# A change to a kernel

A Trainium2 kernel in raw Bass. Each change is traced through the code before it is run; then its result is given, and at the end why.

## The inputs

From the reference program:

~~~python
kernel_name = 'mk_flamingo_gated_d1_seqx_r4_a6e964'
~~~

The reference program's inputs, by name, type and shape:

~~~text
x: float32 [4, 512, 512]
ctx_1024: float32 [4, 512, 256]
g_xattn: float32 [1]
g_ffn: float32 [1]
L0_xattn_Wq: float32 [128, 256]
L0_xattn_bq: float32 [128]
L0_xattn_Wk: float32 [128, 256]
L0_xattn_bk: float32 [128]
L0_ffn_wg_router: float32 [32, 512]
L0_ffn_w_gate: float32 [32, 512, 352]
L0_ffn_w_up: float32 [32, 512, 352]
L0_ffn_w_down: float32 [32, 352, 512]
L0_ffn_ws_gate: float32 [512, 704]
L0_ffn_ws_up: float32 [512, 704]
L0_ffn_ws_down: float32 [704, 512]
~~~

## The kernel

This version passes the check below. Parts that the changes do not touch are left out, as marked.

~~~python
from contextlib import ExitStack
import concourse.bass as bass
from concourse import mybir
F32 = mybir.dt.float32
F32R = mybir.dt.float32r
BF16 = mybir.dt.bfloat16
I32 = mybir.dt.int32
ALU = mybir.AluOpType
ACT = mybir.ActivationFunctionType
AX = mybir.AxisListType.X
P = 128
EPS = 1e-5
TOPK = 6
GATE, UP, DOWN = range(3)
def gated_attention_moe(nc, x, ctx_in, g_xattn, g_ffn, Wq, bq, Wk, bk, wg_router, w_gate, w_up, w_down,
                        ws_gate, ws_up, ws_down, out):
    B, L, D = x.shape
    CX = ctx_in.shape[2]
    E, _, F = w_gate.shape
    T = B * L
    NT = T // P
    LT = L // P
    KD = D // P
    KC = CX // P
    KF = -(-F // P)
    FR = F - (KF - 1) * P
    HALVES = ws_gate.shape[1] // F
    CAP = 2 * (T * TOPK // E)
    NBLK = CAP // P
    MAIN = 4
    NCOL = NBLK + 1
    OTHERS = T // P
    ZERO_ROW = T
    NV = 6
    SH = NT * HALVES
    assert HALVES == 2 and LT == 4 and KD == 4 and D == 512 and NBLK == 6 and SH == E and E % 2 == 0
    xn_dram = nc.dram_tensor("xn_rows", (T + P, D), F32, kind="Internal").ap()
# ... lines 38 to 40 left out
    with ExitStack() as stack:
        def sb(name, shape, dt=F32):
            return stack.enter_context(nc.sbuf_tensor(name, shape, dt))
        def sem(name):
            return stack.enter_context(nc.semaphore(name))
        bank = [stack.enter_context(nc.psum_tensor(f"bank{i}", [P, 512], F32)) for i in range(8)]
        x_sb = sb("x_sb", [P, NT, D])
# ... lines 48 to 53 left out
        ones_bf = sb("ones_bf", [P, P], BF16)
        before = sb("before", [P, P], BF16)
# ... lines 56 to 67 left out
        def stage_a_memory():
            inner = ExitStack()
            def sa(name, shape, dt=F32):
                return inner.enter_context(nc.sbuf_tensor(name, shape, dt))
# ... lines 72 to 91 left out
        def stage_b_memory():
            inner = ExitStack()
            def sa(name, shape, dt=F32):
                return inner.enter_context(nc.sbuf_tensor(name, shape, dt))
# ... lines 96 to 120 left out
        inner_a, A = stage_a_memory()
# ... lines 122 to 124 left out
        inner_b, S = stage_b_memory()
# ... lines 126 to 132 left out
        tanh_done = sem("tanh_done")
        tp_psum = sem("tp_psum")
        tp_hi = sem("tp_hi")
        tp_lo = sem("tp_lo")
        qk_psum = sem("qk_psum")
        qk_hi = sem("qk_hi")
        qk_lo = sem("qk_lo")
        stat_link = sem("stat_link")
# ... lines 141 to 154 left out
        logit_link = sem("logit_link")
        logit_done = sem("logit_done")
# ... lines 157 to 203 left out
        REST = NBLK - MAIN
        TURNS = ["ctx0", "ctx1", "xn0", "x0", "x1", "x2", "att0", "xn1", "att1", "att2", "xn2", "att3", "xn3", "x3"]
        BACK = [t for t in TURNS if t[:2] == "xn"]
        FRONT = [t for t in TURNS if t not in BACK]
        UNITS = 2 + len(FRONT) + (B - 1) * len(TURNS) + len(BACK)
        class Round:
            def __init__(self, f, b):
                self.f, self.b = f, b
                self.turns = TURNS if f is not None and b is not None else FRONT if b is None else BACK
                if b is None:
                    self.base = 2
                elif f is None:
                    self.base = UNITS - len(BACK)
                else:
                    self.base = 2 + len(FRONT) + b * len(TURNS)
            def unit(self, name):
                k = self.turns.index(name)
                return self.base + k, k % 2 + (0 if self.f is not None else 3)
            def logits(self, lt):
                if self.f is not None:
                    return bank[2 + lt % 2][:, 0:2 * E]
                return bank[5][:, 2 * E * (lt % 2):2 * E * (lt % 2 + 1)]
        def shared_piece(n, p):
            f0 = n * F
            if p == DOWN:
                return ws_down[f0:f0 + F, :]
            return (ws_gate, ws_up)[p][:, f0:f0 + F]
        def expert_piece(e, p):
            return (w_gate, w_up, w_down)[p][bass.ds(e, 1), :, :].rearrange("a d f -> (a d) f")
        def main_added(eng):
            eng.wait_ge(added[0], 16 * (E * MAIN // 2))
            eng.wait_ge(added[1], 16 * (E * MAIN // 2))
        def most_rows(eng):
            eng.wait_ge(most_ready, 1)
            return eng.value_load(S["most_i"][0:1, 0:1], min_val=0, max_val=T)
        def rest_of_expert(eng, e, four, three):
            with eng.If(eng.value_load(S["rows_i"][0:1, bass.ds(e, 1)], min_val=0, max_val=T) > (MAIN - 1) * P):
                four()
            with eng.Else():
                three()
        def pass_event(eng, event, before, n=1):
            eng.wait_ge(event, before)
            eng.sem_inc(event, n)
        def main_experts(eng, expert, last_tables):
            last_tables(0)
            expert(0, 0, 2, lambda: last_tables(1))
            last_tables(2)
            expert(1, 1, 2, lambda: last_tables(3))
            last_tables(4)
            with eng.Fori(1, E // 2 - 1) as i:
                expert(2 * i, 0, 2)
                expert(2 * i + 1, 1, 2)
            expert(E - 2, 0, 1)
            expert(E - 1, 1, 0)
        def wait_last_tables(eng):
            def last_tables(k):
                if k == 4:
                    eng.wait_ge(tab_done, E // 4)
            return last_tables
# ... lines 263 to 266 left out
        @block.sync
        def _(sp):
            def load_ctx(b):
                sp.dma_start(A["ctx_sb"][:], ctx_rows[bass.ds(b * L, L), :].rearrange("(t p) c -> p t c", p=P)
                             ).then_inc(ctx_loaded, 16)
            def load_x(b):
                sp.dma_start(x_sb[:, b * LT:(b + 1) * LT, :],
                             x_rows[b * L:(b + 1) * L, :].rearrange("(t p) d -> p t d", p=P)).then_inc(x_in[b], 16)
            def load_raw(src, p, n):
                if isinstance(n, int) and n == 0:
                    pass
                else:
                    sp.wait_ge(w_ready, 3 * n - 2 + p)
                if p < DOWN:
                    sp.dma_start(raw[p][:], src.rearrange("(c p) f -> p c f", p=P)).then_inc(raw_in[p], 16)
                else:
                    sp.dma_start(raw[p][:, 0:KF - 1, :],
                                 src[0:(KF - 1) * P, :].rearrange("(c p) d -> p c d", p=P)).then_inc(raw_in[p], 16)
                    sp.dma_start(raw[p][0:FR, KF - 1, :], src[(KF - 1) * P:F, :]).then_inc(raw_in[p], 16)
            sp.dma_start(A["wqk"][:, 0, :], Wq).then_inc(wqk_loaded, 16)
            sp.dma_start(A["wqk"][:, 1, :], Wk).then_inc(wqk_loaded, 16)
# ... lines 288 to 302 left out
            first = Round(0, None)
            sp.wait_ge(tp_psum, first.unit("ctx1")[0] + 1)
            load_ctx(1)
            for p in range(3):
                load_raw(shared_piece(1, p), p, 1)
            def store_xn(b):
                for lt in range(LT):
                    sp.wait_ge(xn_done, b * LT + lt + 1)
                    sp.dma_start(xn_dram[bass.ds((b * LT + lt) * P, P), :], A["xn"][lt % 2][:]
                                 ).then_inc(xn_stored[lt % 2], 16)
            def store_and_load(b, more):
                if more:
                    sp.wait_ge(tp_psum, Round(b + 1, b).unit("ctx1")[0] + 1)
                    load_ctx(b + 2)
                store_xn(b)
            with sp.Fori(0, B - 2) as b:
                store_and_load(b, True)
            store_xn(B - 2)
            store_xn(B - 1)
            for p in range(3):
                load_raw(expert_piece(0, p), p, 2)
            def store_shared(t):
                sp.wait_ge(shared_added, t + 1)
                sp.dma_start(out_rows[bass.ds(t * P, P), :],
                             x_sb[:, bass.ds(t, 1), :].rearrange("p a d -> p (a d)")).then_inc(shared_stored, 16)
            with sp.Fori(0, NT - 1) as t:
                store_shared(t)
            load_raw(expert_piece(1, GATE), GATE, 3)
# ... lines 331 to 338 left out
                def load_whole(e):
                    for p in range(2):
                        sp.dma_start(raw[p][:], expert_piece(e, p).rearrange("(c p) f -> p c f", p=P)
                                     ).then_inc(o_w_in, 16)
                    src = expert_piece(e, DOWN)
                    sp.dma_start(raw[DOWN][:, 0:KF - 1, :],
                                 src[0:(KF - 1) * P, :].rearrange("(c p) d -> p c d", p=P)).then_inc(o_w_in, 16)
                    sp.dma_start(raw[DOWN][0:FR, KF - 1, :], src[(KF - 1) * P:F, :]).then_inc(o_w_in, 16)
# ... lines 347 to 352 left out
        def _(pool):
            for q in range(2):
                pool.memset(A["xn"][q][:], 0.0).then_inc(consts_done, 1)
            pool.memset(ident[:], 0.0).then_inc(consts_done, 1)
            pool.memset(ones_bf[:], 1.0).then_inc(consts_done, 1)
            pool.memset(A["minus_half"][:], -0.5).then_inc(consts_done, 1)
            pool.wait_ge(consts_done, 5)
# ... lines 360 to 399 left out
            def free_xg(X):
                pool.wait_ge(xT_psum, X - 1)
            def load_xg(X, par):
                pool.dma_start(S["xg"][par][:], xn_dram[bass.ds(X * P, P), :]).then_inc(xg_in[par], 16)
            pool.wait_ge(tp_lo, UNITS - len(BACK))
            for q in range(2):
                pool.wait_ge(xn_stored[q], 16 * 2)
                load_xg(q, q)
            for lt in range(LT):
                inv_std((B - 1) * (1 + LT) + 1 + lt, LT + lt, 1)
            pool.wait_ge(tp_lo, UNITS)
            for q in range(2):
                pool.wait_ge(xn_stored[q], 16 * (1 + NT // 2))
# ... lines 413 to 417 left out
            def index(r, k, e, j):
                pool.tensor_copy(S["add_idx"][k][:], S["add_tab"][:, bass.ds(e * NBLK + j, 1)])
                pool.tensor_copy(S["idx"][k][:], S["row_tab"][:, bass.ds(e * NBLK + j, 1)]).then_inc(idx_done, 1)
            def gather(r, k):
                pool.wait_ge(idx_done, r + 1)
                free_xg(NT + r)
                pool.nop(nofuse=True)
                pool.indirect_dma_start(out=S["xg"][k % 2][:], out_offset=None, in_=xn_dram,
                                        in_offset=bass.IndirectOffsetOnAxis(ap=S["idx"][k][:], axis=0)
                                        ).then_inc(xg_in[k % 2], 16)
            def load_block(e, q, j):
                index(MAIN * e + j, MAIN * q + j, e, j)
                gather(MAIN * e + j, MAIN * q + j)
            def scatter(e, q, j):
                k = MAIN * q + j
                pool.wait_ge(y_scaled, MAIN * e + j + 1)
                if isinstance(e, int) and e == 0 and j == 0:
                    pool.wait_ge(shared_stored, 16 * NT)
                else:
                    block_added(e, j - 1)
                pool.nop(nofuse=True)
                pool.indirect_dma_start(out=out_rows, in_=S["ys"][k % 2][:], in_offset=None,
                                        out_offset=bass.IndirectOffsetOnAxis(ap=S["add_idx"][k][:], axis=0),
                                        compute_op=ALU.add).then_inc(added[k % 2], 16)
            def block_added(e, j):
                pool.wait_ge(added[j % 2], 16 * ((MAIN // 2) * e + (j + 2) // 2))
            def pass_transfer(k, event):
                pool.nop(nofuse=True)
                pool.dma_start(S["unused"][0:1, k:k + 1], xn_dram[T:T + 1, 0:1]).then_inc(event, 16)
            def pool_expert(e, q, left, beside=lambda: None):
                def nxt(j):
                    if left:
                        load_block(e + 1, 1 - q, j)
                beside()
                def four():
                    load_block(e, q, 3)
                    scatter(e, q, 0)
                    for j in range(3):
                        nxt(j)
                        scatter(e, q, j + 1)
                def three():
                    pass_event(pool, idx_done, MAIN * e + 3)
                    pool.wait_ge(xg_in[1], 16 * (NT // 2 + (MAIN // 2) * e + 1))
                    pass_transfer(0, xg_in[1])
                    for j in range(3):
                        nxt(j)
                        scatter(e, q, j)
                    block_added(e, 2)
                    pass_transfer(1, added[1])
# ... lines 467 to 474 left out
            with pool.If(most_rows(pool) > MAIN * P):
                with pool.Fori(0, E) as e:
                    for j in range(REST):
# ... lines 478 to 488 left out
                        pool.indirect_dma_start(out=out_rows, in_=o_y[:], in_offset=None,
                                                out_offset=bass.IndirectOffsetOnAxis(ap=S["add_idx"][0][:], axis=0),
                                                compute_op=ALU.add).then_inc(o_added, 16)
                        pool.wait_ge(o_added, 16 * (q + 1))
        @block.scalar
        def _(act):
            def round_unit(u, par, dst, cols=512, shape=None):
                act.wait_ge(tp_psum, u + 1)
                src = bank[par][:, 0:cols]
                act.activation(dst, src if shape is None else shape(src), ACT.Copy).then_inc(tp_hi, 1)
            chunks = lambda v: v.rearrange("p (c t) -> p c t", t=P)
            round_unit(0, 0, A["wqkT"][0][:].rearrange("p a c d -> p (a c) d"), shape=chunks)
            round_unit(1, 1, A["routT"][:, :, 0, :], KD * E, lambda v: v.rearrange("p (c e) -> p c e", e=E))
            def weight_hi(n, slot, p, after_gu=None, after_down=None):
                act.wait_ge(raw_in[p], 16 * (n + 1) if p < DOWN else 32 * (n + 1))
                if p < DOWN and after_gu is not None:
                    act.wait_ge(gu_done, after_gu)
# ... lines 506 to 514 left out
            def do_silu(g):
                act.wait_ge(gu_done, g + 1)
                if not (isinstance(g, int) and g == 0):
                    act.wait_ge(h_done, g)
                act.activation(S["silu"][:], bank[1][:, 0:F], ACT.Silu).then_inc(silu_done, 1)
            def xT_hi_part(X, par):
                act.wait_ge(xT_psum, X + 1)
                act.activation(S["xT"][0][par][:], chunks(bank[0][:]), ACT.Copy).then_inc(xT_hi, 1)
            def act_round(f, b, n):
                R = Round(f, b)
                def turned(name, dst, shape=chunks):
                    if name in R.turns:
                        round_unit(*R.unit(name), dst, shape=shape)
                def ctx_hi(c):
                    turned(f"ctx{c}", A["ctxT"][0][:, c, :], None)
                def qk_hi_part(j):
                    if f is None:
                        return
                    act.wait_ge(qk_psum, 2 * f + j + 1)
                    act.activation(A["qkT"][0][:, j, :], bank[2 + j][:], ACT.Identity, bias=A["b_qk"][:, j:j + 1]
                                   ).then_inc(qk_hi, 1)
                def norm_x(lt):
                    if f is None:
                        return
                    act.wait_ge(rstd_done, (1 + LT) * f - (LT if not isinstance(f, int) or f else 0) + 1)
                    act.activation(A["xl"][:, lt, :], x_sb[:, bass.ds(f * LT + lt, 1), :].rearrange("p a d -> p (a d)"),
                                   ACT.Identity, bias=A["shift"][:, lt:lt + 1], scale=A["rstd"][:, lt:lt + 1]
                                   ).then_inc(xl_done, 1)
                def soft(mt):
                    if f is None:
                        return
                    act.wait_ge(max_done, f * LT + mt + 1)
                    if mt >= 2:
                        act.wait_ge(tp_psum, R.unit(f"att{mt - 2}")[0] + 1)
                    act.activation(A["prob"][mt % 2][:], bank[4 + mt % 2][:], ACT.Exp,
                                   bias=A["neg_max"][:, mt:mt + 1], accum_out=A["psum_row"][:, mt:mt + 1]
                                   ).then_inc(exp_done, 1)
                def norm_prob(mt):
                    if f is None:
                        return
                    act.wait_ge(recip_done, f * LT + mt + 1)
                    act.activation(A["prob"][mt % 2][:], A["prob"][mt % 2][:], ACT.Copy,
                                   scale=A["r_row"][:, mt:mt + 1]).then_inc(prob_done, 1)
                def norm_x2(lt):
                    if b is None:
                        return
                    act.wait_ge(rstd_done, b * (1 + LT) + 3 + lt - (1 if f is None else 0))
                    act.wait_ge(xn_stored[lt % 2], 16 * (1 + (LT // 2) * b + lt // 2))
                    act.activation(A["xn"][lt % 2][:], x_sb[:, bass.ds(b * LT + lt, 1), :].rearrange("p a d -> p (a d)"),
                                   ACT.Identity, bias=A["shift"][:, LT + lt:LT + lt + 1],
                                   scale=A["rstd"][:, LT + lt:LT + lt + 1]).then_inc(xn_done, 1)
                def route_exp(lt):
                    if b is None:
                        return
                    tile = b * LT + lt
                    act.wait_ge(top_done, tile + 1)
                    act.activation(expd[:, bass.ds(tile, 1), :].rearrange("p a e -> p (a e)"), A["logit"][:, lt, :],
                                   ACT.Exp, bias=A["neg_top"][:, lt:lt + 1], accum_out=denom[:, bass.ds(tile, 1)]
                                   ).then_inc(rexp_done, 1)
                def xn_hi(lt):
                    turned(f"xn{lt}", A["xnT"][0][lt % 2][:])
                def x_hi(lt):
                    turned(f"x{lt}", A["xlT"][0][:, lt, :, :])
                def att_hi(mt):
                    turned(f"att{mt}", A["attT"][0][:, :, mt * P:(mt + 1) * P])
                def weights(p):
                    if n is not None:
                        weight_hi(n, n, p)
# ... lines 583 to 623 left out
            act.wait_ge(small_loaded, 16 * 4)
            act.activation(tanh_g[:], g_raw[:], ACT.Tanh).then_inc(tanh_done, 1)
            act_round(0, None, 0)
            with act.Fori(0, B - 1) as b:
                act_round(b + 1, b, None)
            act_round(None, B - 1, 1)
            def hT_hi_part(g):
                act.wait_ge(hT_psum, g + 1)
                src = chunks(bank[3][:, 0:KF * P])
                act.activation(S["hT"][0][:, 0:KF - 1, :], src[:, 0:KF - 1, :], ACT.Copy).then_inc(hT_hi, 1)
                act.activation(S["hT"][0][0:FR, KF - 1, :], src[0:FR, KF - 1, :], ACT.Copy).then_inc(hT_hi, 1)
            def scale_y(e, j):
                act.wait_ge(down_done, SH + MAIN * e + j + 1)
                if not (isinstance(e, int) and e == 0 and j < 2):
                    act.wait_ge(added[j % 2], 16 * ((MAIN // 2) * e + j // 2))
                act.activation(S["ys"][j % 2][:], bank[4][:], ACT.Copy,
                               scale=S["w_tab"][:, bass.ds(e * NBLK + j, 1)]).then_inc(y_scaled, 1)
            act.wait_ge(tp_lo, UNITS)
            act.wait_ge(logit_psum, NT)
            def act_shared(i, last):
                for j in range(4):
                    g = 4 * i + j
                    if not (isinstance(i, int) and i == 0 and j == 0):
                        do_silu(g)
                    if j % 2 == 1:
                        xT_hi_part(2 * i + j // 2 + 1, (j // 2 + 1) % 2)
                    if last and j >= 2:
                        weight_hi(2, 0, j - 2, after_gu=SH - 1)
                    hT_hi_part(g)
                    if last and j == 3:
                        weight_hi(2, 0, DOWN, after_down=SH - 1)
# ... lines 655 to 661 left out
                def silu(e, j):
                    do_silu(SH + MAIN * e + j)
                def x_hi(e, j):
                    xT_hi_part(NT + MAIN * e + j, j % 2)
                def h_hi(e, j):
                    hT_hi_part(SH + MAIN * e + j)
                def weights(p):
                    if left:
                        weight_hi(e + 3, 1 - q, p, after_gu=SH + MAIN * e, after_down=SH + MAIN * e)
                def next_step_0():
                    if left:
                        h_hi(e + 1, 0)
                    if left == 2:
                        weight_hi(e + 4, q, 0, after_gu=SH + MAIN * (e + 1))
# ... lines 676 to 721 left out
            with act.If(most_rows(act) > MAIN * P):
                with act.Fori(0, E) as e:
                    for j in range(REST):
# ... lines 725 to 734 left out
                        act.activation(o_y[:], bank[4][:], ACT.Copy,
                                       scale=S["w_tab"][:, bass.ds(e * NBLK + MAIN + j, 1)]).then_inc(o_scaled, 1)
                act.wait_ge(o_scaled, REST * E)
        @block.vector
        def _(dve):
            chunks = lambda v: v.rearrange("p (c t) -> p c t", t=P)
            def rest_unit(u, par, hi, lo, cols=512, shape=None):
                dve.wait_ge(tp_hi, u + 1)
                src = bank[par][:, 0:cols]
                dve.tensor_tensor(lo, src if shape is None else shape(src), hi, ALU.subtract).then_inc(tp_lo, 1)
            rest_unit(0, 0, A["wqkT"][0][:].rearrange("p a c d -> p (a c) d"),
                      A["wqkT"][1][:].rearrange("p a c d -> p (a c) d"), shape=chunks)
            rest_unit(1, 1, A["routT"][:, :, 0, :], A["routT"][:, :, 1, :], KD * E,
                      lambda v: v.rearrange("p (c e) -> p c e", e=E))
            def weight_lo(n, slot, p):
                if p < DOWN:
                    dve.wait_ge(w_hi_done, 4 * n + p + 1)
                    dve.tensor_tensor(w_lo[slot][p][:], raw[p][:], w_hi[slot][p][:], ALU.subtract
                                      ).then_inc(w_ready, 1)
                else:
                    dve.wait_ge(w_hi_done, 4 * n + 4)
                    dve.tensor_tensor(w_lo[slot][p][:, 0:KF - 1, :], raw[p][:, 0:KF - 1, :],
                                      w_hi[slot][p][:, 0:KF - 1, :], ALU.subtract)
                    dve.tensor_tensor(w_lo[slot][p][0:FR, KF - 1, :], raw[p][0:FR, KF - 1, :],
                                      w_hi[slot][p][0:FR, KF - 1, :], ALU.subtract).then_inc(w_ready, 1)
            def make_h(g):
                dve.wait_ge(silu_done, g + 1)
                if not (isinstance(g, int) and g == 0):
                    dve.wait_ge(hT_psum, g)
                dve.tensor_tensor(S["h"][:], bank[2][:, 0:F], S["silu"][:], ALU.mult).then_inc(h_done, 1)
            def xT_lo_part(X, par):
                dve.wait_ge(xT_hi, X + 1)
                dve.tensor_tensor(S["xT"][1][par][:], chunks(bank[0][:]), S["xT"][0][par][:], ALU.subtract
                                  ).then_inc(xT_lo, 1)
            def dve_round(f, b, n):
                R = Round(f, b)
                def turned(name, hi, lo, shape=chunks):
                    if name in R.turns:
                        rest_unit(*R.unit(name), hi, lo, shape=shape)
                def ctx_lo(c):
                    turned(f"ctx{c}", A["ctxT"][0][:, c, :], A["ctxT"][1][:, c, :], None)
                def xn_lo(lt):
                    turned(f"xn{lt}", A["xnT"][0][lt % 2][:], A["xnT"][1][lt % 2][:])
                def x_lo(lt):
                    turned(f"x{lt}", A["xlT"][0][:, lt, :, :], A["xlT"][1][:, lt, :, :])
                def att_lo(mt):
                    turned(f"att{mt}", A["attT"][0][:, :, mt * P:(mt + 1) * P], A["attT"][1][:, :, mt * P:(mt + 1) * P])
                stats_before = (LT * f + LT * f - LT if not isinstance(f, int) or f else 0) if f is not None else None
                def stats_x():
                    if f is None:
                        return
                    for lt in range(LT):
                        dve.bn_stats(A["stats"][:, lt, :],
                                     x_sb[:, bass.ds(f * LT + lt, 1), :].rearrange("p a d -> p (a d)")
                                     ).then_inc(stat_link, 1)
                    dve.wait_ge(stat_link, stats_before + LT)
                    dve.nop(nofuse=True)
                    for lt in range(LT):
                        ins = dve.bn_aggr(A["mv"][:, lt, :], A["stats"][:, lt, :])
                    ins.then_inc(stats_done, 1)
                def qk_lo_part(j):
                    if f is None:
                        return
                    dve.wait_ge(qk_hi, 2 * f + j + 1)
                    dve.scalar_tensor_tensor(A["qkT"][1][:, j, :], bank[2 + j][:], A["b_qk"][:, j:j + 1],
                                             A["qkT"][0][:, j, :].bitcast(F32), ALU.add, ALU.subtract).then_inc(qk_lo, 1)
                def row_max(mt):
                    if f is None:
                        return
                    dve.wait_ge(energy_done, f * LT + mt + 1)
                    dve.tensor_reduce(A["neg_max"][:, mt:mt + 1], bank[4 + mt % 2][:], AX, ALU.max, negate=True
                                      ).then_inc(max_done, 1)
                def recip(mt):
                    if f is None:
                        return
                    dve.wait_ge(exp_done, f * LT + mt + 1)
                    dve.reciprocal(A["r_row"][:, mt:mt + 1], A["psum_row"][:, mt:mt + 1]).then_inc(recip_done, 1)
                def add_attended(lt):
                    if b is None:
                        return
                    tile = b * LT + lt
                    row = x_sb[:, bass.ds(tile, 1), :].rearrange("p a d -> p (a d)")
                    dve.wait_ge(attend_done, tile + 1)
                    dve.scalar_tensor_tensor(row, bank[6 + lt % 2][:], tanh_g[:, 0:1], row, ALU.mult, ALU.add
                                             ).then_inc(x2_done, 1)
                    dve.wait_ge(x2_done, tile + 1)
                    dve.nop(nofuse=True)
                    dve.bn_stats(A["stats"][:, LT + lt, :], row).then_inc(stat_link, 1)
                    dve.wait_ge(stat_link, LT * (b + 2) + LT * b + lt + 1 if f is not None else LT * B + LT * b + lt + 1)
                    dve.nop(nofuse=True)
                    dve.bn_aggr(A["mv"][:, LT + lt, :], A["stats"][:, LT + lt, :]).then_inc(stats_done, 1)
                def best(lt):
                    if b is None:
                        return
                    dve.wait_ge(logit_psum, b * LT + lt + 1)
                    ps = R.logits(lt)
                    dve.tensor_copy(A["logit_lo"][:], ps[:, E:2 * E]).then_inc(logit_link, 1)
                    dve.wait_ge(logit_link, b * LT + lt + 1)
                    dve.tensor_tensor(A["logit"][:, lt, :], ps[:, 0:E], A["logit_lo"][:], ALU.add).then_inc(logit_done, 1)
                    dve.wait_ge(logit_done, b * LT + lt + 1)
                    dve.nop(nofuse=True)
                    dve.max(A["top8"][:, lt, :], A["logit"][:, lt, :]).then_inc(top_link, 1)
                    dve.wait_ge(top_link, b * LT + lt + 1)
                    dve.nop(nofuse=True)
                    dve.max_index(A["top_at"][:, lt, :], A["top8"][:, lt, :], A["logit"][:, lt, :]
                                  ).then_inc(index_done, 1)
                    dve.tensor_scalar(A["neg_top"][:, lt:lt + 1], A["top8"][:, lt, 0:1], -1.0, None, ALU.mult
                                      ).then_inc(top_done, 1)
                def keep_top():
                    if b is None:
                        return
                    dve.wait_ge(index_done, (b + 1) * LT)
                    dve.tensor_copy(top_f[:, bass.ds(b * LT, LT), :], A["top_at"][:]).then_inc(top_kept, 1)
                def weights(p):
                    if n is not None:
                        weight_lo(n, n, p)
# ... lines 851 to 887 left out
                xn_lo(2)
                att_lo(3)
                best(2)
                xn_lo(3)
                x_lo(3)
                best(3)
                keep_top()
            dve.wait_ge(x_in[0], 16)
            dve_round(0, None, 0)
            for q in range(1, B):
                dve.wait_ge(x_in[q], 16)
            with dve.Fori(0, B - 1) as b:
                dve_round(b + 1, b, None)
            dve_round(None, B - 1, 1)
            step = [0]
            def link(ins):
                step[0] += 1
                ins.then_inc(route, 1)
                dve.wait_ge(route, step[0])
# ... lines 907 to 911 left out
            def hT_lo_part(g):
                dve.wait_ge(hT_hi, 2 * g + 2)
                src = chunks(bank[3][:, 0:KF * P])
                dve.tensor_tensor(S["hT"][1][:, 0:KF - 1, :], src[:, 0:KF - 1, :], S["hT"][0][:, 0:KF - 1, :],
                                  ALU.subtract)
                dve.tensor_tensor(S["hT"][1][0:FR, KF - 1, :], src[0:FR, KF - 1, :], S["hT"][0][0:FR, KF - 1, :],
                                  ALU.subtract).then_inc(hT_lo, 1)
            def add_shared(t):
                dve.wait_ge(down_done, 2 * t + 2)
                row = x_sb[:, bass.ds(t, 1), :].rearrange("p a d -> p (a d)")
                dve.scalar_tensor_tensor(row, bank[4][:], tanh_g[:, 1:2], row, ALU.mult, ALU.add
                                         ).then_inc(shared_added, 1)
# ... lines 924 to 940 left out
            def finish_tables(i):
# ... lines 942 to 956 left out
                dve.wait_ge(tab_link, 6 * i + 2)
                dve.tensor_tensor(S["u2"][:], S["u1"][:], tab[:, :, 5, 0:NBLK], ALU.add).then_inc(tab_link, 1)
                dve.wait_ge(tab_link, 6 * i + 4)
                dve.tensor_tensor(S["v2"][:], row, S["v1"][:], ALU.subtract).then_inc(tab_link, 1)
                flat = lambda v: v[:].rearrange("p e a -> p (e a)")
                cols = bass.ds(4 * NBLK * i, 4 * NBLK)
# ... lines 963 to 970 left out
            def mark_chosen(ks):
                iota_all = iota_e[:].rearrange("p (a e) -> p a e", a=1).to_broadcast([P, NT, E])
                for k in ks:
                    at_k = top_f[:, :, k:k + 1].to_broadcast([P, NT, E])
                    link(dve.tensor_tensor(S["mask" if k == 0 else "hit"][:], iota_all, at_k, ALU.is_equal))
                    if k:
                        link(dve.tensor_tensor(S["mask"][:], S["mask"][:], S["hit"][:], ALU.add))
                if TOPK - 1 in ks:
                    dve.tensor_copy(S["mask_bf"][:], S["mask"][:]).then_inc(mask_ready, 1)
            def weigh():
                link(dve.reciprocal(S["rz"][:], denom[:]))
                link(dve.tensor_tensor(S["score"][:], expd[:], over_e(S["rz"]), ALU.mult))
                link(dve.tensor_tensor(S["score"][:], S["score"][:], S["mask"][:], ALU.mult))
                link(dve.tensor_reduce(S["tsum"][:], S["score"][:], AX, ALU.add))
                link(dve.tensor_scalar(S["tsum"][:], S["tsum"][:], 1e-20, None, ALU.add))
                link(dve.reciprocal(S["trec"][:], S["tsum"][:]))
                link(dve.tensor_tensor(S["score"][:], S["score"][:], over_e(S["trec"]), ALU.mult))
            def split_weights():
                for part in range(3):
                    link(dve.tensor_copy(S["w3"][:, :, :, part], S["score"][:]))
                    if part < 2:
                        link(dve.tensor_tensor(S["score"][:], S["score"][:], S["w3"][:, :, :, part], ALU.subtract))
# ... lines 993 to 1040 left out
            def dve_last_tables(k):
                if k == 0:
                    finish_tables(E // 4 - 2)
                if k < 4:
                    table_values(E - 4 + k, k % 2, False)
                else:
                    finish_tables(E // 4 - 1)
            dve.wait_ge(most_ready, 1)
            def dve_expert(e, q, left, beside=lambda: None):
                def h(e, j):
                    make_h(SH + MAIN * e + j)
                def x_lo(e, j):
                    xT_lo_part(NT + MAIN * e + j, j % 2)
                def h_lo(e, j):
                    hT_lo_part(SH + MAIN * e + j)
                def weights(p):
                    if left:
                        weight_lo(e + 3, 1 - q, p)
                def next_step_0():
                    if left:
                        h_lo(e + 1, 0)
                    if left == 2:
                        weight_lo(e + 4, q, 0)
# ... lines 1064 to 1109 left out
        def _(pe):
            def product(ps, lhs, rhs, start, stop):
                pe.matmul(ps, lhs[0], rhs[0], start=start, stop=False)
                pe.matmul(ps, lhs[0], rhs[1], start=False, stop=False)
                return pe.matmul(ps, lhs[1], rhs[0], start=False, stop=stop)
            def unit_free(u):
                pe.wait_ge(tp_lo, u - 1)
            pe.wait_ge(consts_done, 6)
            pe.wait_ge(wqk_loaded, 16 * 3)
            for a in range(2):
                for c in range(KC):
                    ins = pe.transpose(bank[0][:, (a * KC + c) * P:(a * KC + c + 1) * P],
                                       A["wqk"][:, a, c * P:(c + 1) * P], ident[:])
            ins.then_inc(tp_psum, 1)
            for c in range(KD):
                ins = pe.transpose(bank[1][:, c * E:(c + 1) * E], A["rout"][:, c * P:(c + 1) * P], ident[0:E, 0:E])
            ins.then_inc(tp_psum, 1)
            def turn_x(X, par, count):
                pe.wait_ge(xg_in[par], 16 * count)
                if not (isinstance(X, int) and X == 0):
                    pe.wait_ge(xT_lo, X)
                for c in range(KD):
                    ins = pe.transpose(bank[0][:, c * P:(c + 1) * P], S["xg"][par][:, c * P:(c + 1) * P], ident[:])
                ins.then_inc(xT_psum, 1)
            def gate_up(n, slot, X, par):
                pe.wait_ge(xT_lo, X + 1)
                pe.wait_ge(w_ready, 3 * n + 2)
                for c in range(KD):
                    for s, parts in ((0, (w_hi, w_lo)), (1, (w_hi,))):
                        for w in parts:
                            for q in range(2):
                                first = c == 0 and s == 0 and w is w_hi
                                ins = pe.matmul(bank[1 + q][:, 0:F], S["xT"][s][par][:, c, :], w[slot][q][:, c, :],
                                                start=first, stop=c == KD - 1 and s == 1)
                ins.then_inc(gu_done, 1)
            def pe_round(f, b):
                R = Round(f, b)
                def turn(name, parts):
                    u, par = R.unit(name)
                    unit_free(u)
                    for k, part in enumerate(parts):
                        ins = pe.transpose(bank[par][:, k * P:(k + 1) * P], part, ident[:])
                    ins.then_inc(tp_psum, 1)
                def turn_ctx(c):
                    if f is None:
                        return
                    pe.wait_ge(ctx_loaded, 16 * (f + 1))
                    turn(f"ctx{c}", [A["ctx_sb"][:, t, c * P:(c + 1) * P] for t in range(LT)])
                def queries_keys():
                    if f is None:
                        return
                    pe.wait_ge(tp_lo, R.unit("ctx1")[0] + 1)
                    for a in range(2):
                        for c in range(KC):
                            ins = product(bank[2 + a][:], [A["wqkT"][s][:, a, c, :] for s in range(2)],
                                          [A["ctxT"][s][:, c, :] for s in range(2)], c == 0, c == KC - 1)
                        ins.then_inc(qk_psum, 1)
                def turn_x_rows(lt):
                    if f is None:
                        return
                    pe.wait_ge(xl_done, f * LT + lt + 1)
                    turn(f"x{lt}", [A["xl"][:, lt, c * P:(c + 1) * P] for c in range(KD)])
                def energy(mt):
                    if f is None:
                        return
                    if mt >= 2:
                        pe.wait_ge(exp_done, f * LT + mt - 1)
                    pe.wait_ge(qk_lo, 2 * f + 2)
                    product(bank[4 + mt % 2][:], [A["qkT"][s][:, 0, mt * P:(mt + 1) * P] for s in range(2)],
                            [A["qkT"][s][:, 1, :] for s in range(2)], True, True).then_inc(energy_done, 1)
                def turn_prob(mt):
                    if f is None:
                        return
                    pe.wait_ge(prob_done, f * LT + mt + 1)
                    turn(f"att{mt}", [A["prob"][mt % 2][:, c * P:(c + 1) * P] for c in range(KD)])
                def attend(lt):
                    if b is None:
                        return
                    if lt >= 2:
                        pe.wait_ge(x2_done, b * LT + lt - 1)
                    pe.wait_ge(tp_lo, R.base)
                    for c in range(KD):
                        ins = product(bank[6 + lt % 2][:], [A["xlT"][s][:, lt, c, :] for s in range(2)],
                                      [A["attT"][s][:, c, :] for s in range(2)], c == 0, c == KD - 1)
                    ins.then_inc(attend_done, 1)
                def turn_xn(lt):
                    if b is None:
                        return
                    pe.wait_ge(xn_done, b * LT + lt + 1)
                    if f is None and lt == 0:
                        pe.wait_ge(logit_done, b * LT)
                    turn(f"xn{lt}", [A["xn"][lt % 2][:, c * P:(c + 1) * P] for c in range(KD)])
                def logits(lt):
                    if b is None:
                        return
                    pe.wait_ge(tp_lo, R.unit(f"xn{lt}")[0] + 1)
                    if lt >= 2:
                        pe.wait_ge(logit_done, b * LT + lt - 1)
                    ps, rout = R.logits(lt), A["routT"]
                    for c in range(KD):
                        pe.matmul(ps[:, 0:2 * E], A["xnT"][0][lt % 2][:, c, :],
                                  rout[:, c, :, :].rearrange("p s e -> p (s e)"), start=c == 0, stop=True,
                                  skip_group_check=True)
                    for c in range(KD):
                        ins = pe.matmul(ps[:, 0:E], A["xnT"][1][lt % 2][:, c, :], rout[:, c, 0, :], start=False,
                                        stop=True, skip_group_check=True)
                    ins.then_inc(logit_psum, 1)
                turn_ctx(0)
                turn_ctx(1)
                attend(0)
                queries_keys()
                attend(1)
                if f is None:
# ... lines 1223 to 1254 left out
            def turn_h(g):
                pe.wait_ge(h_done, g + 1)
                if not (isinstance(g, int) and g == 0):
                    pe.wait_ge(hT_lo, g)
                for c in range(KF):
                    n = P if c < KF - 1 else FR
                    ins = pe.transpose(bank[3][0:n, c * P:(c + 1) * P], S["h"][:, c * P:c * P + n], ident[:])
                ins.then_inc(hT_psum, 1)
            def down(g, n, slot, start, stop):
                pe.wait_ge(hT_lo, g + 1)
                pe.wait_ge(w_ready, 3 * n + 3)
                for c in range(KF):
                    k = P if c < KF - 1 else FR
                    ins = product(bank[4][:], [S["hT"][s][0:k, c, :] for s in range(2)],
                                  [w[slot][DOWN][0:k, c, :] for w in (w_hi, w_lo)],
                                  start and c == 0, stop and c == KF - 1)
                ins.then_inc(down_done, 1)
            def fill_table(i, j, first=False):
                pe.wait_ge(vals_done, 4 * i + j + 1)
                if j == 0 and not first:
                    pe.wait_ge(tab_copied, i)
                W = NV * NCOL
                for t in range(NT):
                    ins = pe.matmul(bank[5][:, j * W:(j + 1) * W], S["onehot"][j % 2][:, t, :],
                                    S["vals"][j % 2][:, t, :, :].rearrange("p v a -> p (v a)"),
                                    start=t == 0, stop=t == NT - 1)
                ins.then_inc(tab_psum, 1)
            def rank_rows():
                pe.wait_ge(mask_ready, 1)
                pe.wait_ge(x2_done, NT)
                flat = S["mask_bf"][:].rearrange("p t e -> p (t e)")
                pe.matmul(bank[6][:], before[:], flat, start=True, stop=True)
                for d in range(1, NT):
                    pe.matmul(bank[6][:, d * E:], ones_bf[:], flat[:, 0:(NT - d) * E], start=False, stop=True,
                              skip_group_check=True)
                for t in range(NT):
                    ins = pe.matmul(bank[7][:, 0:E], ones_bf[:], flat[:, t * E:(t + 1) * E], start=t == 0, stop=t == NT - 1)
                ins.then_inc(ranked, 1)
            def pe_shared(i, first=False, second=False):
                for j in range(4):
                    g = 4 * i + j
                    half, t = j % 2, 2 * i + j // 2
                    if first and j == 0:
                        pe.wait_ge(tp_lo, UNITS)
                    if not (first and j < 2):
                        gate_up(half, half, t, (j // 2) % 2)
                    if half:
                        par = (j // 2 + 1) % 2
                        turn_x(t + 1, par, i + 1 + (j // 2 + 1) // 2)
                        if not (first and j == 1):
                            pe.wait_ge(shared_added, t)
                        down(g - 1, 0, 0, True, False)
                    elif not (first and j == 0):
                        down(g - 1, 1, 1, False, True)
                    turn_h(g)
                    if first:
                        if j == 2:
                            rank_rows()
                    elif j:
                        fill_table(i - 1, j - 1, second)
                    elif not second:
                        fill_table(i - 2, 3)
# ... lines 1317 to 1320 left out
            def pe_last_tables(k):
                i = E // 4 - 1
                if k == 0:
                    fill_table(i - 1, 3)
                else:
                    fill_table(i, k - 1)
            def pe_expert(e, q, left, beside=lambda: None):
                def gu(e, j, q):
                    gate_up(2 + e, q, NT + MAIN * e + j, j % 2)
                def x(e, j):
                    turn_x(NT + MAIN * e + j, j % 2, NT // 2 + (MAIN // 2) * e + 1 + j // 2)
                def dn(j):
                    if isinstance(e, int) and e == 0 and j == 0:
                        pe.wait_ge(shared_added, NT)
                    else:
                        pe.wait_ge(y_scaled, MAIN * e + j)
                    down(SH + MAIN * e + j, 2 + e, q, True, True)
                def h(e, j):
                    turn_h(SH + MAIN * e + j)
# ... lines 1340 to 1412 left out
_INS = ['x', 'ctx_1024', 'g_xattn', 'g_ffn', 'L0_xattn_Wq', 'L0_xattn_bq', 'L0_xattn_Wk', 'L0_xattn_bk',
        'L0_ffn_wg_router', 'L0_ffn_w_gate', 'L0_ffn_w_up', 'L0_ffn_w_down', 'L0_ffn_ws_gate', 'L0_ffn_ws_up',
        'L0_ffn_ws_down']
_OUT = ((4, 512, 512), 'float32')
def kernel(**inputs):
# ... lines 1418 to 1423 left out
    for name in _INS:
        a = _np.ascontiguousarray(inputs[name])
        arrays[f"in_{name}"] = a
        args.append(nc.dram_tensor(f"in_{name}", a.shape, _mybir.dt.from_np(a.dtype), kind="ExternalInput").ap())
    shape, dtype = _OUT
    out = nc.dram_tensor("out_0", shape, _mybir.dt.from_np(_np.dtype(dtype)), kind="ExternalOutput").ap()
# ... lines 1430 to 1433 left out
~~~

## The check

Each version is built for the chip and then run in the instruction-level simulator with its race detector on. The run must end, and the outputs must be finite and agree with the reference within bounds. A version can fail by a data race, a semaphore race, a deadlock, NaN or inf, wrong values, a read of memory that it has not written, or a refusal by the build. The simulator fills memory that was never written with NaN and refuses most reads of bytes that still belong to an earlier tile. The race detector takes semaphore waits and drains, with what follows from them, as order. Queue order serves between TensorE's matmuls and transposes, except in the row-tile case below; on another engine it does not order a compute instruction's write after an earlier compute instruction's read, whatever the distance. It also counts as data races, when nothing orders them, two engines on one PSUM bank and 32-partition quadrant, reads included; two matmuls from different row tiles of one tiling mode into one bank and quadrant; and two Pool instructions in which different Q7 cores both read or both write the same 16 partitions, the cores being counted from each operand's start partition. A wait on an engine's compute instruction covers its earlier compute instructions. Most reads of SBUF or PSUM bytes last written under another tensor's name are refused, padding included.

## Change 1, to the kernel above

~~~diff
--- before.py
+++ after.py
@@ -273,9 +273,7 @@
                 sp.dma_start(x_sb[:, b * LT:(b + 1) * LT, :],
                              x_rows[b * L:(b + 1) * L, :].rearrange("(t p) d -> p t d", p=P)).then_inc(x_in[b], 16)
             def load_raw(src, p, n):
-                if isinstance(n, int) and n == 0:
-                    pass
-                else:
+                if not (isinstance(n, int) and n == 0):
                     sp.wait_ge(w_ready, 3 * n - 2 + p)
                 if p < DOWN:
                     sp.dma_start(raw[p][:], src.rearrange("(c p) f -> p c f", p=P)).then_inc(raw_in[p], 16)
@@ -310,13 +308,10 @@
                     sp.wait_ge(xn_done, b * LT + lt + 1)
                     sp.dma_start(xn_dram[bass.ds((b * LT + lt) * P, P), :], A["xn"][lt % 2][:]
                                  ).then_inc(xn_stored[lt % 2], 16)
-            def store_and_load(b, more):
-                if more:
-                    sp.wait_ge(tp_psum, Round(b + 1, b).unit("ctx1")[0] + 1)
-                    load_ctx(b + 2)
+            with sp.Fori(0, B - 2) as b:
+                sp.wait_ge(tp_psum, Round(b + 1, b).unit("ctx1")[0] + 1)
+                load_ctx(b + 2)
                 store_xn(b)
-            with sp.Fori(0, B - 2) as b:
-                store_and_load(b, True)
             store_xn(B - 2)
             store_xn(B - 1)
             for p in range(3):
@@ -537,7 +532,8 @@
                     if f is None:
                         return
                     act.wait_ge(rstd_done, (1 + LT) * f - (LT if not isinstance(f, int) or f else 0) + 1)
-                    act.activation(A["xl"][:, lt, :], x_sb[:, bass.ds(f * LT + lt, 1), :].rearrange("p a d -> p (a d)"),
+                    act.activation(A["xl"][:, lt, :],
+                                   x_sb[:, bass.ds(f * LT + lt, 1), :].rearrange("p a d -> p (a d)"),
                                    ACT.Identity, bias=A["shift"][:, lt:lt + 1], scale=A["rstd"][:, lt:lt + 1]
                                    ).then_inc(xl_done, 1)
                 def soft(mt):
@@ -560,7 +556,8 @@
                         return
                     act.wait_ge(rstd_done, b * (1 + LT) + 3 + lt - (1 if f is None else 0))
                     act.wait_ge(xn_stored[lt % 2], 16 * (1 + (LT // 2) * b + lt // 2))
-                    act.activation(A["xn"][lt % 2][:], x_sb[:, bass.ds(b * LT + lt, 1), :].rearrange("p a d -> p (a d)"),
+                    act.activation(A["xn"][lt % 2][:],
+                                   x_sb[:, bass.ds(b * LT + lt, 1), :].rearrange("p a d -> p (a d)"),
                                    ACT.Identity, bias=A["shift"][:, LT + lt:LT + lt + 1],
                                    scale=A["rstd"][:, LT + lt:LT + lt + 1]).then_inc(xn_done, 1)
                 def route_exp(lt):
@@ -797,7 +794,8 @@
                         return
                     dve.wait_ge(qk_hi, 2 * f + j + 1)
                     dve.scalar_tensor_tensor(A["qkT"][1][:, j, :], bank[2 + j][:], A["b_qk"][:, j:j + 1],
-                                             A["qkT"][0][:, j, :].bitcast(F32), ALU.add, ALU.subtract).then_inc(qk_lo, 1)
+                                             A["qkT"][0][:, j, :].bitcast(F32), ALU.add, ALU.subtract
+                                             ).then_inc(qk_lo, 1)
                 def row_max(mt):
                     if f is None:
                         return
@@ -820,7 +818,8 @@
                     dve.wait_ge(x2_done, tile + 1)
                     dve.nop(nofuse=True)
                     dve.bn_stats(A["stats"][:, LT + lt, :], row).then_inc(stat_link, 1)
-                    dve.wait_ge(stat_link, LT * (b + 2) + LT * b + lt + 1 if f is not None else LT * B + LT * b + lt + 1)
+                    fronts = LT * (b + 2) if f is not None else LT * B
+                    dve.wait_ge(stat_link, fronts + LT * b + lt + 1)
                     dve.nop(nofuse=True)
                     dve.bn_aggr(A["mv"][:, LT + lt, :], A["stats"][:, LT + lt, :]).then_inc(stats_done, 1)
                 def best(lt):
@@ -830,7 +829,8 @@
                     ps = R.logits(lt)
                     dve.tensor_copy(A["logit_lo"][:], ps[:, E:2 * E]).then_inc(logit_link, 1)
                     dve.wait_ge(logit_link, b * LT + lt + 1)
-                    dve.tensor_tensor(A["logit"][:, lt, :], ps[:, 0:E], A["logit_lo"][:], ALU.add).then_inc(logit_done, 1)
+                    dve.tensor_tensor(A["logit"][:, lt, :], ps[:, 0:E], A["logit_lo"][:], ALU.add
+                                      ).then_inc(logit_done, 1)
                     dve.wait_ge(logit_done, b * LT + lt + 1)
                     dve.nop(nofuse=True)
                     dve.max(A["top8"][:, lt, :], A["logit"][:, lt, :]).then_inc(top_link, 1)
@@ -894,6 +894,7 @@
                 keep_top()
             dve.wait_ge(x_in[0], 16)
             dve_round(0, None, 0)
+            dve.wait_ge(tanh_done, 1)
             for q in range(1, B):
                 dve.wait_ge(x_in[q], 16)
             with dve.Fori(0, B - 1) as b:
@@ -1202,7 +1203,7 @@
                 def logits(lt):
                     if b is None:
                         return
-                    pe.wait_ge(tp_lo, R.unit(f"xn{lt}")[0] + 1)
+                    pe.wait_ge(tp_hi, R.unit(f"xn{lt}")[0] + 1)
                     if lt >= 2:
                         pe.wait_ge(logit_done, b * LT + lt - 1)
                     ps, rout = R.logits(lt), A["routT"]
@@ -1210,6 +1211,7 @@
                         pe.matmul(ps[:, 0:2 * E], A["xnT"][0][lt % 2][:, c, :],
                                   rout[:, c, :, :].rearrange("p s e -> p (s e)"), start=c == 0, stop=True,
                                   skip_group_check=True)
+                    pe.wait_ge(tp_lo, R.unit(f"xn{lt}")[0] + 1)
                     for c in range(KD):
                         ins = pe.matmul(ps[:, 0:E], A["xnT"][1][lt % 2][:, c, :], rout[:, c, 0, :], start=False,
                                         stop=True, skip_group_check=True)
@@ -1288,7 +1290,8 @@
                     pe.matmul(bank[6][:, d * E:], ones_bf[:], flat[:, 0:(NT - d) * E], start=False, stop=True,
                               skip_group_check=True)
                 for t in range(NT):
-                    ins = pe.matmul(bank[7][:, 0:E], ones_bf[:], flat[:, t * E:(t + 1) * E], start=t == 0, stop=t == NT - 1)
+                    ins = pe.matmul(bank[7][:, 0:E], ones_bf[:], flat[:, t * E:(t + 1) * E],
+                                    start=t == 0, stop=t == NT - 1)
                 ins.then_inc(ranked, 1)
             def pe_shared(i, first=False, second=False):
                 for j in range(4):
~~~

### Trace

1. Inventory of the hunks, in order.
 - `load_raw`: `if/pass/else` becomes `if not`; touches the `w_ready` wait.
 - `store_and_load` is inlined in the `sp.Fori`; touches `tp_psum`, `ctx_loaded`, `xn_stored`.
 - `norm_x`, `norm_x2`, `qk_lo_part`, the `logit_done` add: line breaks.
 - `add_attended`: the `stat_link` target is computed through `fronts`.
 - Vector: `dve.wait_ge(tanh_done, 1)` is added after `dve_round(0, None, 0)`.
 - `logits`: the first wait moves from `tp_lo` to `tp_hi`; the `tp_lo` wait moves between the two matmul loops. Touches `xnT`, banks 2, 3 and 5.
 - `rank_rows`: a line break.

2. `load_raw`. For n the int 0 no wait is issued; for any other n, `sp.wait_ge(w_ready, 3 * n - 2 + p)`. The truth table is unchanged.

3. Sync loop. `store_and_load(b, True)` always took the `more` branch: the wait, then `load_ctx(b + 2)`, then `store_xn(b)`. The inlined body has the same three in the same order, for b = 0 and 1 when B = 4. The following `store_xn(B - 2)` and `store_xn(B - 1)` stay. No wait was lost.

4. `fronts`. With f set it is LT*(b+2), otherwise LT*B. For b=0, lt=0: 8+0+1 = 9. For the last round, b=3, lt=3: 16+12+4 = 32. Both equal the old expression. `b` may be a loop variable, and the sums and multiplications on it are of the same kind as before.

5. `tanh_done`. Could the added wait hang? The increment is ACT's `act.activation(tanh_g[:], g_raw[:], ACT.Tanh).then_inc(tanh_done, 1)`, issued ahead of `act_round(0, None, 0)` behind only `small_loaded` and earlier work. The `tanh_g` scalar is first used by Vector in `add_attended`, which returns when b is None, so round 0 does not use it. The increment does not depend on anything Vector does after round 0. A single increment meets it. No hang and no semaphore race.

6. `logits`, operands first. The first loop reads `A["xnT"][0][lt % 2]` and `routT`. `xnT[0]` is written by ACT in `round_unit`, which increments `tp_hi`; units increment in order, so `tp_hi >= unit+1` covers that write. `routT` both parts came at unit 1 with the low part from Vector; the last-round and middle-round `unit_free` waits, tp_lo >= u-1 with u at least 14, are long past unit 1. The second loop reads `xnT[1]`, written by Vector's `rest_unit` with `tp_lo`; the moved wait stands ahead of that loop. Data into the PE array is therefore ready in both loops. Vector reading `xnT[0]` beside the PE reading it is two reads of SBUF, which is harmless.

7. Accumulation. The first loop's start is at c == 0; a semaphore wait between two matmul loops does not alter flags, and the second loop runs with start=False over columns 0:E, whose bits the first loop set. The result is the same if no other matmul clears those bits meanwhile.

8. Now what the old first wait ordered besides data. `tp_lo` is incremented by Vector, so waiting for xn{lt}'s low part also covered every earlier Vector instruction. `tp_hi` covers earlier ACT instructions instead. Which Vector reads of the logits banks lose their order?
 Middle rounds: `logits` uses bank[2 + lt % 2]. For lt=2 bank 2 was last read by `best(0)`; the wait `logit_done >= b*LT + 1` covers it. For lt=3, bank 3, `logit_done >= b*LT + 2` covers `best(1)`. For lt=0 and 1 the earlier readers are `qk_hi_part` and `qk_lo_part`; `energy` waits `qk_lo >= 2*f + 2`, but the PE's position of energy against logits is left out, so that one stays open.

9. Last round, f None, b = 3. `logits` returns `bank[5][:, 2 * E * (lt % 2):2 * E * (lt % 2 + 1)]`. NT = 16 and SH = E give E = 32, so even lt take columns 0:64 and odd lt columns 64:128 of the same bank 5, all 128 partitions. The Trainium skill's PSUM page states that two engines on one bank and quadrant collide at disjoint columns too. So `logits(3)` must be ordered after `best(2)`'s reads, and the columns do not separate them.

10. Counts for lt = 3. UNITS = 2+10+3*14+4 = 58, so the last base is 54 and xn3 is unit 57.
 - Old: `tp_lo >= 58`. The printed tail of `dve_round` is `xn_lo(2)`, `att_lo(3)`, `best(2)`, `xn_lo(3)`, `x_lo(3)`, `best(3)`, `keep_top()`. `att_lo(3)` and `x_lo(3)` are not in BACK. So `best(2)`, which reads bank 5 in its `tensor_copy` and `tensor_tensor`, stands ahead of the increment to 58, and the old wait closed the pair.
 - New: `tp_hi >= 58`, then `logit_done >= 12 + 3 - 1 = 14`. Fourteen `logit_done` increments mean `best(1)` of this round has read, not `best(2)`, which makes 15. The `tp_lo >= 58` wait now comes after four matmuls have written bank 5.

11. Does another path cover `best(2)`? `turn("xn3")` has `unit_free(57)`: `tp_lo >= 56`, which is xn1's low part, ahead of `best(2)`. `xn_done >= 16` comes from `norm_x2(3)`, whose printed waits are `rstd_done` and `xn_stored`, neither fed by `best`. ACT's `xn_hi(3)` waits on `tp_psum` for unit 57 only. The one possible cover is ACT's `route_exp(2)`, which waits `top_done >= 15` and so follows `best(2)`; it would cover only if issued ahead of `xn_hi(3)` (or `norm_x2(3)`). ACT's order in `act_round` is left out, so this is not settled by a printed line.

12. Without that cover the schedule is: `logits(2)` raises `logit_psum` to 15; Vector begins `best(2)`, reading bank 5; the PE, with `tp_hi` at 58, writes bank 5 columns 64:128. PE write against Vector read, same bank and quadrants. The same question holds for `logits(1)` against `best(0)`: lt=1 has no `logit_done` wait at all, and only the old `tp_lo` wait could order it, as far as printed lines show.

13. Weighing. Every other hunk is equivalent or an added safe wait. The operands of the early matmuls are ready, so values and hangs are not at risk. The moved wait also carried the bank 5 order in the last round, and the remaining `logit_done` wait is one tile too old for a bank shared by consecutive tiles. The forecast is a PSUM bank conflict between `logits` and `best` in the last round, tempered by the unseen place of `route_exp`.

Verdict before the run: it fails with a data race (chance of passing: 14 in 100).

### Result

The version failed with a data race.

~~~text
PsumBankConflict: PSUM bank conflict (core 0): PE WRITE(bank5) and the earlier DVE READ(bank5) both use PSUM bank 5, partitions 0-31, and nothing orders them: the earlier instruction is DVE instruction #244 and engine PE is only synchronized with DVE instructions through #239.
Prior Instruction I-3254 : DVE TensorTensor wait:S[logit_link]>=13 out=[dt.float32@logit_set:[[128, 128], [1, 32]]] in=[dt.float32@bank5_set:[[512, 128], [1, 32]], dt.float32@logit_lo_set:[[32, 128], [1, 32]]] op=AluOpType.add  update:S[logit_done]++1
Current Instruction I-5005 :  PE Matmult wait:S[tp_hi]>=56 out=[dt.float32@bank5_set+64:[[512, 128], [1, 64]]] in=[dt.float32r@routT_set:[[256, 128], [1, 64]], dt.float32r@xnT0_1_set:[[512, 128], [1, 128]]] start_tensor_calc=True stop_tensor_calc=True tile_size=(128, 128) tile_position=(0, 0) 
~~~

## Trying a fix

Steps 9 and 12 found this fault. The Matmult's `tp_hi>=56`, offset 64, is `logits(1)` of round 3; the TensorTensor's `logit_link>=13` is `best(0)`. A repair needs `logit_done >= b * LT + lt` before each single-bank write, which also covers lt 2 and 3.

~~~diff
--- before.py
+++ after.py
@@ -1205,5 +1205,7 @@
                         return
                     pe.wait_ge(tp_hi, R.unit(f"xn{lt}")[0] + 1)
-                    if lt >= 2:
+                    if f is None and lt:
+                        pe.wait_ge(logit_done, b * LT + lt)
+                    elif lt >= 2:
                         pe.wait_ge(logit_done, b * LT + lt - 1)
                     ps, rout = R.logits(lt), A["routT"]
~~~

Targets 13, 14 and 15 now cover `best(0)`, `best(1)` and `best(2)`; `turn_xn` already covers lt 0 with 12. The early `tp_hi` start stays. A hang is unlikely, since the old order already required those reads before each `logits`. The message names only the last round, so the middle rounds' `qk_lo_part` reads are likely ordered, though the position of `energy` is not printed. A later hidden fault is the remaining risk. Chance of passing: 90 in 100.

The patched version passed the check.

The run confirms that the reported pair is ordered and that the check finds no second fault; it was not run on a chip. The patch cures the fault: `best` of the previous tile has read bank 5 before the next tile's first matmuls. It gives up only that overlap in the last round and keeps the early `tp_hi` start. The forecast's "A repair needs" is too strong: the `tp_lo` wait put back in its old place orders the pair too, but it undoes the change to `logits`. The forecast's remark on the middle rounds leaned on left-out lines; the run raised no complaint there.

## Why change 1 failed

The deciding rule, from the message and the Trainium skill's PSUM page, is bank × quadrant, disjoint columns included. A wait moved later no longer orders the instructions that now stand ahead of it, in anything it carried and not just operand readiness; where nothing else gives that order, it is lost.

For lt = 1, `if lt >= 2:` gave no `logit_done` wait, so before the change only the Vector progress behind `tp_lo` protected the read. The kernel before the change passed with that wait, and the message shows that nothing else orders the pair, so `xn_lo(1)`, which raises `tp_lo` to 56, must follow `best(0)` on Vector, though its place is left out.

On a chip. A chip would be harmed whenever the two overlap in time: a collision error and wrong read data.

The trace in hindsight. Steps 9 and 10 laid out the shared bank 5 and the lost `tp_lo` order. Step 12's second pair, `logits(1)` against `best(0)`, is the one reported; tile 3 against `best(2)` was not reported.

Step 11's "The one possible cover is ACT's `route_exp(2)`" stands on the printed lines. `attend(3)` waits `x2_done >= 14`, but that is raised by `add_attended(1)`, which comes before `best(2)`. `add_attended(3)`, whose `stats_done` leads to xn3, has to precede `xn_lo(3)`, and if the last round follows the printed tail, it is queued ahead of `best(2)` and cannot cover its reads. The place of `route_exp` is left out, so the step rightly left that cover open.

The result settles that nothing covered tile 1. The pairs of tiles 2 and 3 were not run to a verdict; the patched version waits for 14 and 15 there. Step 8's open doubt about middle rounds drew no complaint in the patched version, which keeps the early `tp_hi` wait.

To carry over. When a wait is moved later or put on another semaphore, check every earlier access that the old wait also ordered before the instructions that it no longer covers. In PSUM this includes another engine's reads and writes of the same bank and quadrant, at disjoint columns too, for every round's bank map; each such pair needs some other order.
